# A change to a kernel

A Trainium2 kernel in raw Bass. Each change is traced through the code before it is run; then its result is given, and at the end why.

## The inputs

From the reference program:

~~~python
kernel_name = 'mk_xattn_ffn_d1_seqx_r4_8cfda9'
~~~

The reference program's inputs, by name, type and shape:

~~~text
x: float32 [32, 112, 256]
ctx_1024: float32 [32, 375, 256]
mask_1x1xSxS2_fk1: float32 [1, 1, 112, 375]
L0_xattn_wq_w: float32 [256, 256]
L0_xattn_wq_b: float32 [256]
L0_xattn_wk_w: float32 [256, 256]
L0_xattn_wk_b: float32 [256]
L0_xattn_wv_w: float32 [256, 256]
L0_xattn_wv_b: float32 [256]
L0_xattn_wo_w: float32 [256, 256]
L0_xattn_wo_b: float32 [256]
L0_ffn_rms_w: float32 [256]
L0_ffn_gate_w: float32 [8, 256]
L0_ffn_W1: float32 [8, 256, 1024]
L0_ffn_b1: float32 [8, 1024]
L0_ffn_W2: float32 [8, 1024, 256]
L0_ffn_b2: float32 [8, 256]
~~~

## The kernel

This version passes the check below. Parts that the changes do not touch are left out, as marked.

~~~python
from contextlib import ExitStack
import concourse.bass as bass
from concourse import mybir
ALU = mybir.AluOpType
ACT = mybir.ActivationFunctionType
F32 = mybir.dt.float32
F16 = mybir.dt.float16
BF16 = mybir.dt.bfloat16
I32 = mybir.dt.int32
U32 = mybir.dt.uint32
AX_X = mybir.AxisListType.X
AX_XY = mybir.AxisListType.XY
P = 128
B, T, D = 32, 112, 256
S, CHUNKS = 375, 3
KEYS = CHUNKS * P
ROWS = tuple(min(P, S - c * P) for c in range(CHUNKS))
H = 16
DH = D // H
DT = D // P
HPT = H // DT
VW = DH + 1
QUAD = 4
QUADS = H // QUAD
UNITS = QUADS * CHUNKS
QROWS = T // QUADS
PROB_BUFFERS = 6
NEG_BIG = -1e9
EXPERTS, F = 8, 1024
FT = F // P
FFN_TILES = (B * T + EXPERTS * (P - 1)) // P
DIRECT = B // 2
GROUPS = ((0, 0), (0, 1), (1, 0), (1, 1))
PAIRS = P // (2 * DH)
SCALE_K, SCALE_Q, SCALE_V = 64.0, 64.0, 64.0
SCALE_SCORES = SCALE_K * SCALE_Q
SCALE_W, SCALE_X = 256.0, 64.0
PASSES = ((0, 0), (0, 1), (1, 0))
NO_TOKEN = 8192
ROUNDER = 1.5 * 2.0 ** 23
DOUBLES, SINGLES = 13, FFN_TILES - 2 * 13
UNITS_FFN = DOUBLES + SINGLES
XS_BUFFERS, OUT_BUFFERS, H_BANKS = 8, 4, 4
BANK = 512
ARENA_B = 18960
W_CHUNK = EXPERTS * DT * F // B
LN_EPS, RMS_EPS = 1e-5, 1e-6
PEELED_FIRST, UNROLL = 4, 2
def unit_tiles(u):
    return (2 * u, 2 * u + 1) if u < DOUBLES else (u + DOUBLES,)
def unit_chunks(u):
    return range(4 * u, 4 * u + 4) if u < DOUBLES else range(2 * (u + DOUBLES), 2 * (u + DOUBLES) + 2)
def tiles_through(u):
    return unit_tiles(u)[-1] + 1
def chunks_through(u):
    return unit_chunks(u)[-1] + 1
class Step:
    def __init__(self, base, i=0, in_loop=False):
        self.base, self.i, self.in_loop = base, i, in_loop
    def batch(self, lag):
        return self.i * UNROLL + (self.base - lag) if self.in_loop else self.base - lag
    def exists(self, lag):
        return self.in_loop or 0 <= self.base - lag < B
    def parity(self, lag):
        return (self.base - lag) % 2
    def half(self, lag):
        return self.i + (self.base - lag) // 2 if self.in_loop else (self.base - lag) // 2
def run_steps(eng, body, first=PEELED_FIRST, turn=None):
    last = first + (B - 2 - first) // UNROLL * UNROLL
    for s in range(-1, first):
        body(Step(s))
    for start, stop in ((first, last),) if turn is None else ((first, turn), (turn, last)):
        with eng.Fori(0, (stop - start) // UNROLL) as i:
            for k in range(UNROLL):
                body(Step(start + k, i, True))
    for s in range(last, B + 3):
        body(Step(s))
def wait_count(eng, sem, value):
    if not isinstance(value, int) or value > 0:
        eng.wait_ge(sem, value)
def wait_apart(eng, sem, value, passed):
    if not isinstance(value, int) or value > 0:
        eng.wait_ge(sem, value)
        eng.sem_inc(passed, 1)
def build(nc, x, ctx, mask, wq, bq, wk, bk, wv, bv, wo, bo, rms_w, gate_w, w1, b1, w2, b2, out):
    rows = nc.dram_tensor("rows", [T, B, 2 * D], F32).ap()
    score_rows = nc.dram_tensor("score_rows", [T, B], F32).ap()
    w2_spill = nc.dram_tensor("w2_spill", [P, B - DIRECT, 2, W_CHUNK], F16).ap()
    q_spill = [nc.dram_tensor(f"q_spill{i}", [2, P, DT * 2 * T], F16).ap() for i in range(2)]
    k_spill = [nc.dram_tensor(f"k_spill{i}", [2, P, DT * KEYS], F16).ap() for i in range(2)]
    with ExitStack() as stack:
        def sb(name, shape, dt=F32):
            return stack.enter_context(nc.sbuf_tensor(name, shape, dt))
        def sem(name):
            return stack.enter_context(nc.semaphore(name))
# ... lines 96 to 99 left out
        def carve(which, parts, *shape):
            n = 1
            for d in shape:
                n *= d
            n += n % 2
            if which == "a" and used["a"] + n > arena_a.shape[1]:
                which = "b"
            at = used[which]
            used[which] += n
            arena = arena_a if which == "a" else arena_b
            assert used[which] <= arena.shape[1], (which, used)
            n = 1
            for d in shape:
                n *= d
            flat = arena[0:parts, at:at + n]
            if len(shape) == 1:
                return flat
            names = "abcd"[:len(shape)]
            return flat.rearrange(f"p ({' '.join(names)}) -> p {' '.join(names)}",
                                  **{k: v for k, v in zip(names, shape)})
        ident = sb("ident", [P, P])
# ... lines 121 to 124 left out
        earlier = sb("earlier", [P, 2, EXPERTS * (B + 1)], BF16)
# ... lines 126 to 146 left out
        mask_bias = carve("a", T, S)
        mask_keys = carve("a", P, QUADS * CHUNKS * P // 2).bitcast(BF16).rearrange("p (g c k) -> p g c k", g=QUADS, c=CHUNKS)
        pair_rows = carve("a", P, 2)
        pair_keep = carve("a", P, 2, T)
# ... lines 151 to 157 left out
        x_in = [carve("a", T, D) for _ in range(2)]
        x_tail = carve("a", T, D)
        x_res = [carve("a", T, D) for _ in range(2)]
        xn = carve("a", T, D)
        xnT = carve("a", P, DT, T)
        q_split = carve("a", P, DT * T).bitcast(F16).rearrange("p (s j t) -> p s j t", s=2, j=DT)
        q_parts = [carve("a", P, 2 * DT * T).bitcast(F16).rearrange("p (s j a t) -> p s j a t", s=2, j=DT, a=2)
                   for _ in range(2)]
        k_parts = [carve("a", P, DT * KEYS).bitcast(F16).rearrange("p (s j k) -> p s j k", s=2, j=DT) for _ in range(2)]
        q_stack_words = [carve("a", P, PAIRS * DT * T) for _ in range(2)]
        q_stack = [words.bitcast(F16).rearrange("p (r j a t) -> p r j a t", r=PAIRS, j=DT, a=2)
                   for words in q_stack_words]
        ctx_in = [carve("b", P, CHUNKS, D) for _ in range(2)]
        ctx_parts = [carve("b", P, DT * KEYS).bitcast(F16).rearrange("p (s j k) -> p s j k", s=2, j=DT)
                     for _ in range(2)]
        k_stack_words = [carve("a", P, PAIRS * DT * KEYS // 2) for _ in range(2)]
        k_stack = [words.bitcast(F16).rearrange("p (r j k) -> p r j k", r=PAIRS, j=DT) for words in k_stack_words]
        wv_in = q_stack_words[0][:, 0:DT * D].rearrange("p (t d) -> p t d", t=DT)
        wq_in, wk_in = [words[:, 0:DT * D].rearrange("p (t d) -> p t d", t=DT) for words in k_stack_words]
        b1_rows = k_stack_words[0][0:EXPERTS * FT, DT * D:DT * D + P]
        gw_rows = k_stack_words[1][0:EXPERTS, DT * D:DT * D + D]
        keep_diagonal = q_stack_words[1][0:T, 0:T]
        keep_ones = q_stack_words[1][0:T, T:T + P]
        v_aug = [carve("b", P, CHUNKS, H, VW) for _ in range(2)]
        mask_rows = q_stack_words[1][:, 2 * P:2 * P + KEYS]
        probsT = [carve("b" if i < 2 else "a", P, QUAD * T) for i in range(PROB_BUFFERS)]
        masked_scores = [carve("ab"[i], T, (S + 1) // 2).bitcast(BF16)[:, 0:S] for i in range(2)]
        maxima = carve("a", T, P)
# ... lines 186 to 247 left out
            "p (b n) -> p b n", b=B)[:, :, 0:FFN_TILES]
        in_tile_of = carve("b", T, B * FFN_TILES).bitcast(BF16).rearrange("p (b s n) -> p b s n", b=B, s=2)
        at_place = carve("b", T, B * P // 2).bitcast(BF16).rearrange("p (b q) -> p b q", b=B)
        found_b = carve("b", P, FFN_TILES)
        gather_f = carve("b", P, FFN_TILES)
        scatter_f = carve("b", P, FFN_TILES)
        empty_f = carve("b", P, FFN_TILES)
        unit_cmp = carve("b", 1, UNITS_FFN, EXPERTS)
        unit_sum = carve("b", 1, UNITS_FFN)
        ps = stack.enter_context(nc.psum_tensor("ps", [P, 8, 512], F32))
        scoreT_bank = [ps[:, c, :] for c in range(CHUNKS)]
        shared_bank = [ps[:, CHUNKS + r, :] for r in range(QUAD)]
        proj_bank, ctx_bank = shared_bank[0:2], shared_bank[1:3]
        tail_bank, route_bank, max_bank = shared_bank[2], shared_bank[3], scoreT_bank[CHUNKS - 1]
        out_bank = ps[:, 7, :]
        rank_bank, count_bank, token_bank = ps[:, 0, :], ps[:, 1, :], ps[:, 2, :]
        constants = sem("constants")
        const_dve = sem("const_dve")
        mask_ready = sem("mask_ready")
        weights_loaded = sem("weights_loaded")
        setup_pe = sem("setup_pe")
        setup_copied = sem("setup_copied")
        ctx_loaded = [sem("ctx_loaded0"), sem("ctx_loaded1")]
        x_loaded = [sem("x_loaded0"), sem("x_loaded1")]
        x_tail_loaded = sem("x_tail_loaded")
        mask_cleared = sem("mask_cleared")
        mask_loaded = sem("mask_loaded")
        ln1_stats = sem("ln1_stats")
        ln1_mean = sem("ln1_mean")
        ln1_var = sem("ln1_var")
        rstd_ready = sem("rstd_ready")
        xn_ready = sem("xn_ready")
        res_ready = sem("res_ready")
        ctxT_ready = sem("ctxT_ready")
        ctx_high_ready = sem("ctx_high_ready")
        ctx_low_ready = sem("ctx_low_ready")
        keys_ready = sem("keys_ready")
        k_high_ready = sem("k_high_ready")
        k_low_ready = sem("k_low_ready")
        values_ready = sem("values_ready")
        values_copied = sem("values_copied")
        xnT_ready = sem("xnT_ready")
        xnT_copied = sem("xnT_copied")
        queries_ready = sem("queries_ready")
        q_high_ready = sem("q_high_ready")
        q_low_ready = sem("q_low_ready")
        q_parts_ready = sem("q_parts_ready")
        weights_high_ready = sem("weights_high_ready")
# ... lines 296 to 353 left out
        score_loaded = [sem(f"score_loaded{i}") for i in range(XS_BUFFERS)]
        out_ready = sem("out_ready")
        out_stored = [sem(f"out_stored{i}") for i in range(OUT_BUFFERS)]
        dve_passed = sem("dve_passed")
        sp_passed = sem("sp_passed")
        pool_passed = sem("pool_passed")
        block = stack.enter_context(nc.Block())
        N_WEIGHTS = 12
        Q_MOVED, K_MOVED = 16 * len(GROUPS), 16 * len(GROUPS)
        N_CONST_POOL = 2
        N_CONST_DVE = 27
        N_SETUP_COPIED = 6
        CTX_LOADED = 16 * 2
        @block.sync
        def _(sp):
            def load_batch(b, parity):
                sp.dma_start(ctx_in[parity][:, 0:CHUNKS - 1], ctx[bass.ds(b, 1), 0:(CHUNKS - 1) * P].rearrange(
                    "o (c k) d -> k (o c) d", c=CHUNKS - 1)).then_inc(ctx_loaded[parity], 16)
                sp.dma_start(ctx_in[parity][0:ROWS[-1], CHUNKS - 1], ctx[bass.ds(b, 1), (CHUNKS - 1) * P:S].rearrange(
                    "o k d -> k (o d)")).then_inc(ctx_loaded[parity], 16)
                sp.dma_start(x_in[parity], x[bass.ds(b, 1)].rearrange(
                    "o t d -> t (o d)")).then_inc(x_loaded[parity], 16)
            sp.sem_inc(w2_spilled, 16)
            load_batch(0, 0)
            for dst, src in ((wk_in, wk), (wv_in, wv), (wq_in, wq), (wo_sb, wo)):
                sp.dma_start(dst, src.rearrange("(t p) n -> p t n", p=P)).then_inc(weights_loaded, 16)
            sp.dma_start(bv_cols, bv.rearrange("(t p) -> p t", p=P),
                         allow_slow_non_contiguous=True).then_inc(weights_loaded, 16)
            sp.dma_start(mask_bias, mask.rearrange("a b t s -> (a b t) s")).then_inc(weights_loaded, 16)
            sp.dma_start(bvo, bo.partition_broadcast(T)).then_inc(weights_loaded, 16)
            sp.dma_start(rms_cols, rms_w.rearrange("(t p) -> p t", p=P),
                         allow_slow_non_contiguous=True).then_inc(weights_loaded, 16)
# ... lines 386 to 392 left out
            def step(st):
                if st.exists(0):
                    b, par = st.batch(0), st.parity(0)
                    wait_apart(sp, scoresT_ready, UNITS * (b - 1) if st.in_loop or b > 1 else 0, sp_passed)
                    wait_apart(sp, k_spilled, 16 * (b + 1), sp_passed)
                    for g, (part, _) in enumerate(GROUPS):
                        sp.dma_start(k_stack[par][32 * g:32 * g + 32].rearrange("p r j k -> p r (j k)"),
                                     k_spill[par][part].rearrange("(r i) n -> i r n", r=PAIRS)
                                     ).then_inc(k_stacked[par], 16)
                    wait_apart(sp, q_spilled, 16 * (b + 1), sp_passed)
                    for g, (_, part) in enumerate(GROUPS):
                        sp.dma_start(q_stack[par][32 * g:32 * g + 32].rearrange("p r j a t -> p r (j a t)"),
                                     q_spill[par][part].rearrange("(r i) n -> i r n", r=PAIRS)
                                     ).then_inc(q_stacked[par], 16)
                if st.exists(0) and st.exists(-2):
                    wait_apart(sp, ctxT_ready, DT * (st.batch(0) + 1), sp_passed)
                    wait_apart(sp, xn_ready, st.batch(0) + 1, sp_passed)
                    load_batch(st.batch(-2), st.parity(-2))
                if st.exists(1):
                    b = st.batch(1)
                    wait_apart(sp, res_ready, b, sp_passed)
                    sp.dma_start(x_tail, x[bass.ds(b, 1)].rearrange("o t d -> t (o d)")).then_inc(x_tail_loaded, 16)
                    if st.base - 1 >= DIRECT:
                        wait_apart(sp, w2_split_ready, b + 1, sp_passed)
                        sp.dma_start(w2_spill[:, bass.ds(b - DIRECT, 1), :, :].rearrange("p o s n -> p s (o n)"),
                                     w2_split).then_inc(w2_spilled, 16)
                if st.exists(-1):
                    b, par = st.batch(-1), st.parity(-1)
                    wait_apart(sp, w2_split_ready, b - 1 if st.in_loop or b > 1 else 0, sp_passed)
                    cols = slice(par * W_CHUNK, (par + 1) * W_CHUNK)
                    sp.dma_start(w_in[0][par], w1.rearrange("e (t p) f -> (e t) p f", p=P)[
                        bass.ds(st.half(-1), 1), :, cols].rearrange("o p f -> p (o f)")).then_inc(w_staged[par], 16)
                    sp.dma_start(w_in[1][par].rearrange("p (f d) -> p f d", d=D),
                                 w2.rearrange("e (f p) d -> (e f) p d", p=P)[
                        bass.ds(b * (W_CHUNK // D), W_CHUNK // D)].rearrange("f p d -> p f d")
                                 ).then_inc(w_staged[par], 16)
                    wait_apart(sp, k_stacked[par], K_MOVED * st.half(-1), sp_passed)
                    wait_apart(sp, k_low_ready, DT * (b + 1), sp_passed)
                    sp.dma_start(k_spill[par].rearrange("s p n -> p s n"),
                                 k_parts[par].rearrange("p s j k -> p s (j k)")).then_inc(k_spilled, 16)
                    wait_apart(sp, q_stacked[par], Q_MOVED * st.half(-1), sp_passed)
                    wait_apart(sp, q_parts_ready, 2 * (b + 1), sp_passed)
                    sp.dma_start(q_spill[par].rearrange("s p n -> p s n"),
                                 q_parts[par].rearrange("p s j a t -> p s (j a t)")).then_inc(q_spilled, 16)
                if st.exists(3):
                    wait_apart(sp, centred_ready, st.batch(3) + 1, sp_passed)
                    sp.dma_start(rows[:, bass.ds(st.batch(3), 1), :].rearrange("t o d -> t (o d)"),
                                 row_tile[st.parity(3)]).then_inc(rows_spilled[st.parity(3)], 16)
# ... lines 441 to 460 left out
        def _(pool):
            pool.memset(ident[:, :], 0.0).then_inc(constants, 1)
            pool.wait_ge(constants, 1)
            pool.affine_select(out=ident[:, :], in_=ident[:, :], compare_op=ALU.not_equal, fill=1.0,
# ... lines 465 to 467 left out
            def queries_rstd(b):
                wait_count(pool, xn_ready, b)
                pool.wait_ge(ln1_mean, b + 1)
                pool.tensor_tensor(var1, mv1[:, 1:2], eps_ln, ALU.add).then_inc(ln1_var, 1)
                pool.wait_ge(ln1_var, b + 1)
                pool.tensor_tensor(rstd, var1, minus_half, ALU.pow).then_inc(rstd_ready, 1)
            def split_w1(st):
# ... lines 475 to 477 left out
                scale = w1_scale[:, bass.ds(st.half(0), 1)].to_broadcast([P, W_CHUNK])
                pool.wait_ge(w_staged[par], 32 * (st.half(0) + 1))
                wait_apart(pool, w2_split_ready, b, pool_passed)
                pool.tensor_tensor(w_scaled, w_in[0][par], scale, ALU.mult).then_inc(w1_scaled, 1)
# ... lines 482 to 497 left out
            def mask_queries(st):
                b, par = st.batch(-1), st.parity(-1)
                wait_count(pool, q_spilled, 16 * (b - 1) if st.in_loop or b > 1 else 0)
                wait_count(pool, scores_ready, QUADS * (b - 1) if st.in_loop or b > 1 else 0)
                rows = pair_keep.unsqueeze(1).to_broadcast([P, DT, 2, T])
                for part in range(2):
                    pool.wait_ge(q_low_ready if part else q_high_ready, DT * (b + 1))
                    pool.tensor_tensor(q_parts[par][:, part], q_split[:, part].unsqueeze(2).to_broadcast([P, DT, 2, T]),
                                       rows, ALU.mult).then_inc(q_parts_ready, 1)
            def residual(st):
                b, par = st.batch(1), st.parity(1)
                pool.wait_ge(x_tail_loaded, 16 * (b + 1))
                wait_count(pool, x1_ready, b - 1 if st.in_loop or b > 1 else 0)
                pool.tensor_tensor(x_res[par], x_tail, bvo, ALU.add).then_inc(res_ready, 1)
            def routed_factor(st):
                b = st.batch(2)
                wait_count(pool, centred_ready, b)
                pool.wait_ge(ln2_mean, b + 1)
                pool.tensor_tensor(var2, mv2[:, 1:2], eps_two, ALU.add).then_inc(ln2_var, 1)
                pool.wait_ge(ln2_var, b + 1)
                pool.tensor_tensor(ln2, var2, minus_half, ALU.pow).then_inc(ln2_rstd, 1)
            def route_constants():
                done = [0]
                def then(instruction):
                    done[0] += 1
                    instruction.then_inc(route_const, 1)
                    pool.wait_ge(route_const, done[0])
                def numbers(dst, pattern, base=0, per_partition=0):
                    parts, n = dst.shape[0], 1
                    for d in dst.shape[1:]:
                        n *= d
                    stage = w_scaled[0:parts, 0:n].bitcast(I32)
                    if len(dst.shape) == 3:
                        stage = stage.rearrange("p (a b) -> p a b", a=dst.shape[1])
                    then(pool.iota(stage, pattern=pattern, base=base, channel_multiplier=per_partition))
                    then(pool.tensor_copy(dst, stage))
# ... lines 534 to 589 left out
            def token(t, which):
                return bass.IndirectOffsetOnAxis(ap=tokens[:, t, which:which + 1], axis=0)
# ... lines 592 to 602 left out
            def scatter(t):
                pool.wait_ge(out_ready, t + 1)
                pool.indirect_dma_start(out=out.rearrange("b t d -> (b t) d"), out_offset=token(t, 1),
                                        in_=out_rows[t % OUT_BUFFERS], in_offset=None, bounds_check=B * T - 1,
                                        oob_is_err=False).then_inc(out_stored[t % OUT_BUFFERS], 16)
# ... lines 608 to 613 left out
        def _(act):
# ... lines 615 to 619 left out
            for t in range(DT):
                nc.scalar.activation(gw_sb[:, t], tail_bank[:, t * EXPERTS:(t + 1) * EXPERTS], ACT.Copy,
                                     scale=rms_cols[:, t:t + 1]).then_inc(setup_copied, 1)
            nc.scalar.activation(b1_sb[:, :, :].rearrange("p e f -> p (e f)"),
                                 tail_bank[:, DT * EXPERTS:DT * EXPERTS + EXPERTS * FT], ACT.Copy
                                 ).then_inc(setup_copied, 1)
            def exponentials(st, quad, chunks):
                b = st.batch(1)
                wait_count(act, pv_done, QUADS * b + quad - 1)
                for c in chunks:
                    n, u = ROWS[c], CHUNKS * quad + c
                    act.wait_ge(scoresT_ready, UNITS * b + u + 1)
                    nc.scalar.activation(probsT[u % PROB_BUFFERS][0:n], scoreT_bank[c][0:n, 0:QUAD * T], ACT.Exp,
                                         scale=1.0 / SCALE_SCORES).then_inc(probs_ready, 1)
            def context_high(b, par, j):
                act.wait_ge(ctxT_ready, DT * b + j + 1)
                wait_count(act, values_ready, 2 * (b - 1) if not isinstance(b, int) or b > 1 else 0)
                nc.scalar.activation(ctx_parts[par][:, 0, j, 0:S], ctx_bank[j][:, 0:S], ACT.Copy
                                     ).then_inc(ctx_high_ready, 1)
            def keys_high(b, par, j):
                act.wait_ge(keys_ready, DT * b + j + 1)
                wait_count(act, k_spilled, 16 * (b - 1) if not isinstance(b, int) or b > 1 else 0)
                wait_count(act, scores_ready, QUADS * (b - 1) if not isinstance(b, int) or b > 1 else 0)
                nc.scalar.activation(k_parts[par][:, 0, j, 0:S], proj_bank[j][:, 0:S], ACT.Identity,
                                     bias=bk_sb[:, j:j + 1]).then_inc(k_high_ready, 1)
            def queries_high(b):
                act.wait_ge(queries_ready, b + 1)
                wait_count(act, q_parts_ready, 2 * b)
                for j in range(DT):
                    nc.scalar.activation(q_split[:, 0, j], proj_bank[0][:, j * T:(j + 1) * T], ACT.Identity,
                                         bias=bq_sb[:, j:j + 1]).then_inc(q_high_ready, 1)
            def copy_values(b, par, i):
                act.wait_ge(values_ready, 2 * b + i + 1)
                wait_count(act, pv_done, QUADS * (b - 1) if not isinstance(b, int) or b > 1 else 0)
                n, rows = (2, P) if i == 0 else (1, ROWS[-1])
                nc.scalar.activation(v_aug[par][0:rows, 2 * i:2 * i + n, :, 0:DH],
                                     proj_bank[1 - i][0:rows, 0:n * D].rearrange("p (c h d) -> p c h d", c=n, h=H),
                                     ACT.Copy, scale=1.0 / SCALE_V).then_inc(values_copied, 1)
            def copy_heads(st):
                b = st.batch(2)
                act.wait_ge(pv_done, QUADS * (b + 1))
                wait_count(act, heads_ready, b)
                nc.scalar.activation(oT, out_bank[:, 0:4 * T].rearrange("p (g t) -> p g t", g=4),
                                     ACT.Copy).then_inc(out_copied, 1)
            def copy_queries_in(b):
                act.wait_ge(xnT_ready, b + 1)
                wait_count(act, queries_ready, b)
                nc.scalar.activation(xnT, proj_bank[0][:, 0:DT * T].rearrange("p (j t) -> p j t", j=DT),
                                     ACT.Copy).then_inc(xnT_copied, 1)
            def copy_attention(st):
                b = st.batch(2)
                act.wait_ge(attT_ready, b + 1)
                wait_count(act, wo_ready, b)
                nc.scalar.activation(attT, tail_bank[:, 0:DT * T].rearrange("p (j t) -> p j t", j=DT),
                                     ACT.Copy).then_inc(attT_copied, 1)
            def copy_routed(st):
                b = st.batch(3)
                act.wait_ge(xrT_ready, b + 1)
                wait_count(act, gate_ready, b)
                nc.scalar.activation(xrT, route_bank[:, 0:DT * T].rearrange("p (j t) -> p j t", j=DT),
                                     ACT.Copy).then_inc(xrT_copied, 1)
            def copy_gate(st):
                b = st.batch(3)
                act.wait_ge(gate_ready, b + 1)
                nc.scalar.activation(gate_logits[:, bass.ds(b, 1), :].rearrange("p o e -> p (o e)"),
                                     route_bank[0:T, 0:EXPERTS], ACT.Copy).then_inc(gate_copied, 1)
            def step(st):
                if st.exists(2):
# ... lines 688 to 704 left out
                if st.exists(1):
                    exponentials(st, 2, (0, 1, 2))
                if st.exists(-1):
                    queries_high(st.batch(-1))
                if st.exists(3):
                    copy_routed(st)
                if st.exists(1):
                    exponentials(st, 3, (0, 1, 2))
                if st.exists(0):
                    copy_values(st.batch(0), st.parity(0), 1)
                if st.exists(-2):
                    for j in range(DT):
                        context_high(st.batch(-2), st.parity(-2), j)
                if st.exists(3):
                    copy_gate(st)
            for j in range(DT):
                context_high(0, 0, j)
            run_steps(act, step)
            act.wait_ge(logits_centred, 1)
            nc.scalar.activation(gate_exp, gate_exp, ACT.Exp).then_inc(gate_exp_ready, 1)
            def rows_high(u):
                n = P * len(unit_tiles(u))
                act.wait_ge(xsT_ready, u + 1)
                if u >= 2:
                    act.wait_ge(h_ready, chunks_through(u - 2))
                nc.scalar.activation(x_parts[u % 2][:, 0, :, 0:n], ps[:, 0, 0:DT * n].rearrange("p (j t) -> p j t", j=DT),
                                     ACT.Copy, scale=SCALE_X).then_inc(x_high_ready, 1)
            def activate(u):
                n = P * len(unit_tiles(u))
                e = act.value_load(unit_expert[0:1, u:u + 1], min_val=0, max_val=EXPERTS - 1)
                for q, g in enumerate(unit_chunks(u)):
# ... lines 736 to 738 left out
                    for i in range(BANK // n):
                        last = nc.scalar.activation(
                            h_act[g % H_BANKS][:, i * n:(i + 1) * n], ps[:, 1 + g % H_BANKS, i * n:(i + 1) * n], ACT.Silu,
                            bias=b1_sb[:, bass.ds(e, 1), q * (BANK // n) + i], scale=1.0 / (SCALE_W * SCALE_X))
                    last.then_inc(h_activated, 1)
            act.wait_ge(route, N_ROUTE)
# ... lines 745 to 750 left out
        def _(pe):
            pe.wait_ge(constants, N_CONST_POOL)
            pe.wait_ge(weights_loaded, 16 * N_WEIGHTS)
            for j in range(DT):
                mm = pe.transpose(tail_bank[:, j * EXPERTS:(j + 1) * EXPERTS], gw_rows[:, j * P:(j + 1) * P],
                                  ident[0:EXPERTS, 0:EXPERTS])
            mm = pe.transpose(tail_bank[:, DT * EXPERTS:DT * EXPERTS + EXPERTS * FT], b1_rows,
                              ident[0:EXPERTS * FT, 0:EXPERTS * FT])
            mm.then_inc(setup_pe, 1)
            pe.wait_ge(const_dve, N_CONST_DVE)
            for j in range(DT):
                mm = pe.matmul(proj_bank[0][0:T, 0:D], bv_rep[:, j, :], wo_sb[:, j, :], start=j == 0, stop=j == DT - 1)
            mm.then_inc(setup_pe, 1)
            pe.matmul(proj_bank[1][:, 0:T], keep_ones, keep_diagonal, start=True, stop=True).then_inc(setup_pe, 1)
            pe.wait_ge(setup_copied, N_SETUP_COPIED)
            def bank_free(st, quad, r):
                if st.exists(0):
                    pe.wait_ge(max_ready, H * st.batch(0) + QUAD * quad + r + 1)
            def scores(st, quad):
                b, par = st.batch(0), st.parity(0)
                j, a = quad // 2, quad % 2
                if quad == 0:
                    pe.wait_ge(q_parts_ready, 2 * b + 1)
                    pe.wait_ge(k_low_ready, DT * (b + 1))
                    wait_count(pe, values_copied, 2 * b)
                    if st.exists(-1):
                        pe.wait_ge(ctx_low_ready, DT * (b + 2))
                    if st.exists(4):
                        wait_count(pe, gate_copied, st.batch(3))
                elif quad == 1:
                    if st.exists(-1):
                        pe.wait_ge(k_low_ready, DT * (b + 2))
                    if st.exists(2):
                        pe.wait_ge(att_ready, st.batch(2) + 1)
                elif quad == 2:
                    if st.exists(-1):
                        pe.wait_ge(xnT_copied, b + 2)
                    pe.wait_ge(values_copied, 2 * b + 1)
                    if st.exists(2):
                        pe.wait_ge(attT_copied, st.batch(2) + 1)
                else:
                    if st.exists(-1):
                        pe.wait_ge(q_low_ready, DT * (b + 2))
                    if st.exists(2):
                        pe.wait_ge(x1_ready, st.batch(2) + 1)
# ... lines 796 to 803 left out
            def transpose_maxima(st):
                pe.wait_ge(max_ready, H * (st.batch(0) + 1))
                if st.exists(1):
                    pe.wait_ge(probs_ready, UNITS * (st.batch(1) + 1))
                pe.transpose(max_bank[:, 0:T], maxima, ident[0:T, 0:T]).then_inc(maxT_ready, 1)
            def scores_transposed(st, quad, chunks):
                b, par = st.batch(1), st.parity(1)
                if quad == 0 and 0 in chunks:
                    pe.wait_ge(max_rows_ready, b + 1)
                    pe.wait_ge(q_stacked[par], Q_MOVED * (st.half(1) + 1))
                    pe.wait_ge(k_stacked[par], K_MOVED * (st.half(1) + 1))
                for c in chunks:
                    u = CHUNKS * quad + c
                    wait_count(pe, probs_ready, UNITS * b + u - (CHUNKS - 1))
                    bank = scoreT_bank[c]
                    pe.matmul(bank[:, 0:QUAD * T], mask_keys[:, quad, c, :],
                              max_rows[par].rearrange("p h t -> p (h t)"), start=True, stop=False)
                    for i in range(2):
                        j, r = quad // 2, (2 * quad + i) % PAIRS
                        mm = pe.matmul(bank[:, 2 * i * T:2 * (i + 1) * T], k_stack[par][:, r, j, c * P:(c + 1) * P],
                                       q_stack[par][:, r, j].rearrange("p a t -> p (a t)"), start=False, stop=i == 1)
                    mm.then_inc(scoresT_ready, 1)
            def values(st, lag, quad):
                b, par = st.batch(lag), st.parity(lag)
                if quad == 0:
                    pe.wait_ge(values_copied, 2 * (b + 1))
                    wait_count(pe, out_copied, b)
                for c in range(CHUNKS):
                    n, u = ROWS[c], CHUNKS * quad + c
                    pe.wait_ge(probs_ready, UNITS * b + u + 1)
                    for r in range(QUAD):
                        mm = pe.matmul(out_bank[32 * r:32 * r + VW, quad * T:(quad + 1) * T],
                                       v_aug[par][0:n, c, QUAD * quad + r, :],
                                       probsT[u % PROB_BUFFERS][0:n, r * T:(r + 1) * T],
                                       start=c == 0, stop=c == CHUNKS - 1)
                mm.then_inc(pv_done, 1)
            def transpose_context(b, par, half, j):
                pe.wait_ge(ctx_loaded[par], CTX_LOADED * (half + 1))
                if j == 0:
                    wait_count(pe, k_low_ready, DT * b)
                for c in range(CHUNKS):
                    n = ROWS[c]
                    mm = pe.transpose(ctx_bank[j][:, c * P:c * P + n], ctx_in[par][0:n, c, j * P:(j + 1) * P],
                                      ident[0:n, 0:n])
                mm.then_inc(ctxT_ready, 1)
            def project_keys(st, j):
                b, par = st.batch(-1), st.parity(-1)
                bank_free(st, 0, j)
                if j == 0:
                    pe.wait_ge(ctx_low_ready, DT * (b + 1))
                for k in range(DT):
                    for n, (w_part, c_part) in enumerate(PASSES):
                        mm = pe.matmul(proj_bank[j][:, 0:S], wk_parts[:, w_part, k, j * P:(j + 1) * P],
                                       ctx_parts[par][:, c_part, k, 0:S], start=k == 0 and n == 0,
                                       stop=k == DT - 1 and n == len(PASSES) - 1)
                mm.then_inc(keys_ready, 1)
            def project_values(st, c):
                b, par = st.batch(0), st.parity(0)
                if c == 0:
                    bank_free(st, 1, 1)
                elif c == CHUNKS - 1:
                    bank_free(st, 3, 0)
                bank = proj_bank[1] if c < CHUNKS - 1 else proj_bank[0]
                for k in range(DT):
                    for n, (w_part, c_part) in enumerate(PASSES):
                        mm = pe.matmul(bank[:, (c % 2) * D:(c % 2 + 1) * D],
                                       ctx_parts[par][:, c_part, k, c * P:(c + 1) * P], wv_parts[:, w_part, k, :],
                                       start=k == 0 and n == 0, stop=k == DT - 1 and n == len(PASSES) - 1)
                if c > 0:
                    mm.then_inc(values_ready, 1)
            def transpose_queries(st):
                b = st.batch(-1)
                bank_free(st, 1, 0)
                pe.wait_ge(k_low_ready, DT * b + 1)
                pe.wait_ge(xn_ready, b + 1)
                for j in range(DT):
                    mm = pe.transpose(proj_bank[0][:, j * T:(j + 1) * T], xn[:, j * P:(j + 1) * P], ident[0:T, 0:T])
                mm.then_inc(xnT_ready, 1)
            def project_queries(st):
                b = st.batch(-1)
                bank_free(st, 2, 0)
                pe.wait_ge(xnT_copied, b + 1)
                for j in range(DT):
                    for k in range(DT):
                        mm = pe.matmul(proj_bank[0][:, j * T:(j + 1) * T], wq_sb[:, k, j * P:(j + 1) * P],
                                       xnT[:, k, :], start=k == 0, stop=k == DT - 1)
                mm.then_inc(queries_ready, 1)
            def transpose_heads(st):
                b = st.batch(2)
                bank_free(st, 0, 2)
                wait_count(pe, x1_ready, b)
                pe.wait_ge(out_copied, b + 1)
                for g in range(4):
                    mm = pe.transpose(tail_bank[0:T, g * P:(g + 1) * P], oT[:, g, :], ident[:, :])
                mm.then_inc(heads_ready, 1)
            def transpose_attention(st):
                bank_free(st, 1, 2)
                pe.wait_ge(att_ready, st.batch(2) + 1)
                for j in range(DT):
                    mm = pe.transpose(tail_bank[:, j * T:(j + 1) * T], att[:, j * P:(j + 1) * P], ident[0:T, 0:T])
                mm.then_inc(attT_ready, 1)
            def project_attention(st):
                bank_free(st, 2, 2)
                pe.wait_ge(attT_copied, st.batch(2) + 1)
                for j in range(DT):
                    mm = pe.matmul(tail_bank[0:T, 0:D], attT[:, j, :], wo_sb[:, j, :],
                                   start=j == 0, stop=j == DT - 1)
                mm.then_inc(wo_ready, 1)
            def transpose_routed(st):
                b = st.batch(3)
                bank_free(st, 2, 3)
                wait_count(pe, gate_copied, b)
                pe.wait_ge(centred_ready, b + 1)
                for j in range(DT):
                    mm = pe.transpose(route_bank[:, j * T:(j + 1) * T], row_tile[st.parity(3)][:, j * P:(j + 1) * P],
                                      ident[0:T, 0:T])
                mm.then_inc(xrT_ready, 1)
            def gate(st):
                b = st.batch(3)
                bank_free(st, 3, 3)
                pe.wait_ge(xrT_copied, b + 1)
                for j in range(DT):
                    mm = pe.matmul(route_bank[0:T, 0:EXPERTS], xrT[:, j, :], gw_sb[:, j, :],
                                   start=j == 0, stop=j == DT - 1)
                mm.then_inc(gate_ready, 1)
            def step(st):
# ... lines 930 to 971 left out
                if st.exists(3):
                    transpose_routed(st)
                if st.exists(1):
                    scores_transposed(st, 3, (0,))
                if st.exists(1):
                    values(st, 1, 2)
                if st.exists(0):
                    scores(st, 3)
                if st.exists(1):
                    scores_transposed(st, 3, (1, 2))
                if st.exists(0):
                    project_values(st, 2)
                if st.exists(-2):
                    for j in range(DT):
                        bank_free(st, 3, 1 + j)
                        transpose_context(st.batch(-2), st.parity(-2), st.half(-2), j)
                if st.exists(3):
                    gate(st)
                if st.exists(0):
                    transpose_maxima(st)
            for j in range(DT):
                transpose_context(0, 0, 0, j)
            run_steps(pe, step)
            pe.wait_ge(route_const, N_ROUTE_CONST)
            pe.wait_ge(route, R_ONEHOT)
            for c in range(2):
                mm = pe.matmul(count_bank[:, c * T:(c + 1) * T],
                               onehot[:, EXPERTS // 2 * c:EXPERTS // 2 * (c + 1), :].rearrange("p e b -> p (e b)"),
                               ones[:, :], start=True, stop=True)
            mm.then_inc(counts_ready, 1)
            pe.wait_ge(route, R_COUNTS)
            for c in range(2):
                pe.matmul(rank_bank[0:T, 0:EXPERTS * (B + 1)], batch_counts[:, c, :], earlier[:, c, :],
                          start=c == 0, stop=False)
# ... lines 1006 to 1074 left out
        def _(dve):
# ... lines 1076 to 1086 left out
            for par in range(2):
                dve.memset(ctx_parts[par][:, :, :, S:KEYS].rearrange("p s j k -> p (s j) k"), 0.0).then_inc(const_dve, 1)
                dve.memset(k_parts[par][:, :, :, S:KEYS].rearrange("p s j k -> p (s j) k"), 0.0).then_inc(const_dve, 1)
            dve.wait_ge(weights_loaded, 16 * N_WEIGHTS)
# ... lines 1091 to 1112 left out
            dve.wait_ge(mask_ready, 2)
            nc.vector.tensor_scalar(keep_diagonal, ident[0:T, 0:T], row_keep, None, ALU.mult).then_inc(const_dve, 1)
            nc.vector.tensor_scalar(mask_bias, mask_bias, NEG_BIG, SCALE_SCORES, ALU.mult, ALU.mult
                                    ).then_inc(mask_ready, 1)
# ... lines 1117 to 1122 left out
            for g in range(QUADS):
                first = slice(32 * g, 32 * g + QUAD)
                dve.memset(mask_keys[first, g].rearrange("p c k -> p (c k)"), 1.0).then_inc(mask_ready, 1)
                nc.vector.tensor_copy(head_rows[first], ident[first, 32 * g:32 * g + QUAD]).then_inc(mask_ready, 1)
                nc.vector.tensor_copy(maxima[:, 32 * g + QUAD:32 * (g + 1)], ident[0:T, QROWS * g:QROWS * (g + 1)]
                                      ).then_inc(const_dve, 1)
            dve.wait_ge(setup_pe, 3)
            nc.vector.tensor_tensor(bvo, proj_bank[0][0:T, 0:D], bvo, ALU.add).then_inc(setup_copied, 1)
            for a in range(2):
                nc.vector.tensor_scalar(pair_keep[:, a], proj_bank[1][:, 0:T], pair_rows[:, a:a + 1], None, ALU.mult
                                        ).then_inc(setup_copied, 1)
            dve.wait_ge(mask_ready, 3 + 3 * QUADS)
            def context_low(b, par, j):
                dve.wait_ge(ctx_high_ready, DT * b + j + 1)
                nc.vector.tensor_tensor(ctx_parts[par][:, 1, j, 0:S], ctx_bank[j][:, 0:S], ctx_parts[par][:, 0, j, 0:S],
                                        ALU.subtract).then_inc(ctx_low_ready, 1)
            def keys_low(b, par, j):
                dve.wait_ge(k_high_ready, DT * b + j + 1)
                nc.vector.scalar_tensor_tensor(
                    out=k_parts[par][:, 1, j, 0:S], in0=proj_bank[j][:, 0:S], scalar=bk_sb[:, j:j + 1],
                    in1=k_parts[par][:, 0, j, 0:S], op0=ALU.add, op1=ALU.subtract).then_inc(k_low_ready, 1)
            def queries_low(b):
                dve.wait_ge(q_high_ready, DT * (b + 1))
                for j in range(DT):
                    nc.vector.scalar_tensor_tensor(
                        out=q_split[:, 1, j], in0=proj_bank[0][:, j * T:(j + 1) * T], scalar=bq_sb[:, j:j + 1],
                        in1=q_split[:, 0, j], op0=ALU.add, op1=ALU.subtract).then_inc(q_low_ready, 1)
            def queries_stats(b, parity, half):
                dve.wait_ge(x_loaded[parity], 16 * (half + 1))
                nc.vector.bn_stats(st1, x_in[parity]).then_inc(ln1_stats, 1)
                wait_apart(dve, ln1_stats, b + 1, dve_passed)
                nc.vector.bn_aggr(mv1, st1).then_inc(ln1_mean, 1)
# ... lines 1155 to 1170 left out
            def spread_maxima(st):
                b, par = st.batch(0), st.parity(0)
                wait_count(dve, scoresT_ready, UNITS * (b - 1) if st.in_loop or b > 1 else 0)
                dve.wait_ge(maxT_ready, b + 1)
                nc.vector.tensor_tensor(max_rows[par], max_bank[:, 0:T].unsqueeze(1).to_broadcast([P, QUAD, T]),
                                        head_rows.unsqueeze(2).to_broadcast([P, QUAD, T]), ALU.mult
                                        ).then_inc(max_rows_ready, 1)
            def normalize_queries(b, par):
                wait_count(dve, xnT_ready, b)
                dve.wait_ge(rstd_ready, b + 1)
                nc.vector.tensor_scalar(xn, x_in[par], mv1[:, 0:1], rstd[:, 0:1], ALU.subtract,
                                        ALU.mult).then_inc(xn_ready, 1)
            def centre(st):
                b, par = st.batch(3), st.parity(3)
                dve.wait_ge(ln2_rstd, b + 1)
                nc.vector.tensor_scalar(row_tile[par][:, 0:D], row_tile[par][:, D:], mv2[:, 0:1], ln2, ALU.subtract,
                                        ALU.mult).then_inc(centred_ready, 1)
            def divide_heads(st):
                b = st.batch(2)
                heads = tail_bank[0:T, :].rearrange("p (h w) -> p h w", w=32)
                dve.wait_ge(heads_ready, b + 1)
                nc.vector.reciprocal(rden, heads[:, :, DH]).then_inc(rden_ready, 1)
                dve.wait_ge(rden_ready, b + 1)
                nc.vector.tensor_tensor(att.rearrange("p (h d) -> p h d", h=H), heads[:, :, 0:DH],
                                        rden.unsqueeze(2).to_broadcast([T, H, DH]), ALU.mult
                                        ).then_inc(att_ready, 1)
            def add_residual(st):
                b, par = st.batch(2), st.parity(2)
                dve.wait_ge(wo_ready, b + 1)
                dve.wait_ge(res_ready, b + 1)
                wait_count(dve, rows_spilled[par], 16 * st.half(2))
                nc.vector.tensor_tensor(row_tile[par][:, D:], tail_bank[0:T, 0:D], x_res[par], ALU.add).then_inc(x1_ready, 1)
                dve.wait_ge(x1_ready, b + 1)
                nc.vector.bn_stats(st2, row_tile[par][:, D:]).then_inc(ln2_stats, 1)
                wait_apart(dve, ln2_stats, b + 1, dve_passed)
                nc.vector.bn_aggr(mv2, st2).then_inc(ln2_mean, 1)
# ... lines 1207 to 1242 left out
            def link(instruction):
                done[0] += 1
                instruction.then_inc(route, 1)
                dve.wait_ge(route, done[0])
            def over_experts(ap):
                return ap.unsqueeze(1).to_broadcast([T, EXPERTS, B])
# ... lines 1249 to 1328 left out
            def rows_low(u):
                n = P * len(unit_tiles(u))
                dve.wait_ge(x_high_ready, u + 1)
                nc.vector.scalar_tensor_tensor(
                    out=x_parts[u % 2][:, 1, :, 0:n], in0=ps[:, 0, 0:DT * n].rearrange("p (j t) -> p j t", j=DT),
                    scalar=SCALE_X, in1=x_parts[u % 2][:, 0, :, 0:n], op0=ALU.mult, op1=ALU.subtract
                    ).then_inc(x_low_ready, 1)
# ... lines 1336 to 1367 left out
R_MAX, R_ONEHOT, R_COUNTS, R_TILES, R_TOKENS, N_ROUTE = 1, 5, 6, 37, 43, 48
N_ROUTE_CONST = 38
_INS = ["x", "ctx_1024", "mask_1x1xSxS2_fk1", "L0_xattn_wq_w", "L0_xattn_wq_b", "L0_xattn_wk_w", "L0_xattn_wk_b",
        "L0_xattn_wv_w", "L0_xattn_wv_b", "L0_xattn_wo_w", "L0_xattn_wo_b", "L0_ffn_rms_w", "L0_ffn_gate_w",
        "L0_ffn_W1", "L0_ffn_b1", "L0_ffn_W2", "L0_ffn_b2"]
def kernel(**inputs):
    import numpy as np
    import concourse.bacc as bacc
    from concourse.bass_utils import run_bass_kernel_spmd
    nc = bacc.Bacc("TRN2", target_bir_lowering=False, num_devices=1)
    arrays, args = {}, []
    for name in _INS:
        a = np.ascontiguousarray(inputs[name])
        arrays[f"in_{name}"] = a
        args.append(nc.dram_tensor(f"in_{name}", a.shape, mybir.dt.from_np(a.dtype), kind="ExternalInput").ap())
    out = nc.dram_tensor("out", (B, T, D), F32, kind="ExternalOutput").ap()
    build(nc, *args, out)
    r = run_bass_kernel_spmd(nc, [arrays], core_ids=[0])
    return r.results[0]["out"]
~~~

## The check

Each version is built for the chip and then run in the instruction-level simulator with its race detector on. The run must end, and the outputs must be finite and agree with the reference within bounds. A version can fail by a data race, a semaphore race, a deadlock, NaN or inf, wrong values, a read of memory that it has not written, or a refusal by the build. The simulator fills memory that was never written with NaN and refuses most reads of bytes that still belong to an earlier tile.

## Change 1, to the kernel above

~~~diff
--- before.py
+++ after.py
@@ -167,7 +167,7 @@
         q_stack_words = [carve("a", P, PAIRS * DT * T) for _ in range(2)]
         q_stack = [words.bitcast(F16).rearrange("p (r j a t) -> p r j a t", r=PAIRS, j=DT, a=2)
                    for words in q_stack_words]
-        ctx_in = [carve("b", P, CHUNKS, D) for _ in range(2)]
+        ctx_in = [carve("b", P, DT, S) for _ in range(2)]
         ctx_parts = [carve("b", P, DT * KEYS).bitcast(F16).rearrange("p (s j k) -> p s j k", s=2, j=DT)
                      for _ in range(2)]
         k_stack_words = [carve("a", P, PAIRS * DT * KEYS // 2) for _ in range(2)]
@@ -257,7 +257,7 @@
         ps = stack.enter_context(nc.psum_tensor("ps", [P, 8, 512], F32))
         scoreT_bank = [ps[:, c, :] for c in range(CHUNKS)]
         shared_bank = [ps[:, CHUNKS + r, :] for r in range(QUAD)]
-        proj_bank, ctx_bank = shared_bank[0:2], shared_bank[1:3]
+        proj_bank = shared_bank[0:2]
         tail_bank, route_bank, max_bank = shared_bank[2], shared_bank[3], scoreT_bank[CHUNKS - 1]
         out_bank = ps[:, 7, :]
         rank_bank, count_bank, token_bank = ps[:, 0, :], ps[:, 1, :], ps[:, 2, :]
@@ -278,7 +278,6 @@
         rstd_ready = sem("rstd_ready")
         xn_ready = sem("xn_ready")
         res_ready = sem("res_ready")
-        ctxT_ready = sem("ctxT_ready")
         ctx_high_ready = sem("ctx_high_ready")
         ctx_low_ready = sem("ctx_low_ready")
         keys_ready = sem("keys_ready")
@@ -363,14 +362,11 @@
         N_CONST_POOL = 2
         N_CONST_DVE = 27
         N_SETUP_COPIED = 6
-        CTX_LOADED = 16 * 2
         @block.sync
         def _(sp):
             def load_batch(b, parity):
-                sp.dma_start(ctx_in[parity][:, 0:CHUNKS - 1], ctx[bass.ds(b, 1), 0:(CHUNKS - 1) * P].rearrange(
-                    "o (c k) d -> k (o c) d", c=CHUNKS - 1)).then_inc(ctx_loaded[parity], 16)
-                sp.dma_start(ctx_in[parity][0:ROWS[-1], CHUNKS - 1], ctx[bass.ds(b, 1), (CHUNKS - 1) * P:S].rearrange(
-                    "o k d -> k (o d)")).then_inc(ctx_loaded[parity], 16)
+                sp.dma_start(ctx_in[parity], ctx[bass.ds(b, 1)].rearrange("o (j p) s -> p (o j) s", p=P)
+                             ).then_inc(ctx_loaded[parity], 16)
                 sp.dma_start(x_in[parity], x[bass.ds(b, 1)].rearrange(
                     "o t d -> t (o d)")).then_inc(x_loaded[parity], 16)
             sp.sem_inc(w2_spilled, 16)
@@ -405,7 +401,7 @@
                                      q_spill[par][part].rearrange("(r i) n -> i r n", r=PAIRS)
                                      ).then_inc(q_stacked[par], 16)
                 if st.exists(0) and st.exists(-2):
-                    wait_apart(sp, ctxT_ready, DT * (st.batch(0) + 1), sp_passed)
+                    wait_apart(sp, ctx_low_ready, DT * (st.batch(0) + 1), sp_passed)
                     wait_apart(sp, xn_ready, st.batch(0) + 1, sp_passed)
                     load_batch(st.batch(-2), st.parity(-2))
                 if st.exists(1):
@@ -631,10 +627,10 @@
                     act.wait_ge(scoresT_ready, UNITS * b + u + 1)
                     nc.scalar.activation(probsT[u % PROB_BUFFERS][0:n], scoreT_bank[c][0:n, 0:QUAD * T], ACT.Exp,
                                          scale=1.0 / SCALE_SCORES).then_inc(probs_ready, 1)
-            def context_high(b, par, j):
-                act.wait_ge(ctxT_ready, DT * b + j + 1)
+            def context_high(b, par, half, j):
+                act.wait_ge(ctx_loaded[par], 16 * (half + 1))
                 wait_count(act, values_ready, 2 * (b - 1) if not isinstance(b, int) or b > 1 else 0)
-                nc.scalar.activation(ctx_parts[par][:, 0, j, 0:S], ctx_bank[j][:, 0:S], ACT.Copy
+                nc.scalar.activation(ctx_parts[par][:, 0, j, 0:S], ctx_in[par][:, j], ACT.Copy
                                      ).then_inc(ctx_high_ready, 1)
             def keys_high(b, par, j):
                 act.wait_ge(keys_ready, DT * b + j + 1)
@@ -714,11 +710,11 @@
                     copy_values(st.batch(0), st.parity(0), 1)
                 if st.exists(-2):
                     for j in range(DT):
-                        context_high(st.batch(-2), st.parity(-2), j)
+                        context_high(st.batch(-2), st.parity(-2), st.half(-2), j)
                 if st.exists(3):
                     copy_gate(st)
             for j in range(DT):
-                context_high(0, 0, j)
+                context_high(0, 0, 0, j)
             run_steps(act, step)
             act.wait_ge(logits_centred, 1)
             nc.scalar.activation(gate_exp, gate_exp, ACT.Exp).then_inc(gate_exp_ready, 1)
@@ -773,8 +769,6 @@
                     pe.wait_ge(q_parts_ready, 2 * b + 1)
                     pe.wait_ge(k_low_ready, DT * (b + 1))
                     wait_count(pe, values_copied, 2 * b)
-                    if st.exists(-1):
-                        pe.wait_ge(ctx_low_ready, DT * (b + 2))
                     if st.exists(4):
                         wait_count(pe, gate_copied, st.batch(3))
                 elif quad == 1:
@@ -837,15 +831,6 @@
                                        probsT[u % PROB_BUFFERS][0:n, r * T:(r + 1) * T],
                                        start=c == 0, stop=c == CHUNKS - 1)
                 mm.then_inc(pv_done, 1)
-            def transpose_context(b, par, half, j):
-                pe.wait_ge(ctx_loaded[par], CTX_LOADED * (half + 1))
-                if j == 0:
-                    wait_count(pe, k_low_ready, DT * b)
-                for c in range(CHUNKS):
-                    n = ROWS[c]
-                    mm = pe.transpose(ctx_bank[j][:, c * P:c * P + n], ctx_in[par][0:n, c, j * P:(j + 1) * P],
-                                      ident[0:n, 0:n])
-                mm.then_inc(ctxT_ready, 1)
             def project_keys(st, j):
                 b, par = st.batch(-1), st.parity(-1)
                 bank_free(st, 0, j)
@@ -981,16 +966,10 @@
                     scores_transposed(st, 3, (1, 2))
                 if st.exists(0):
                     project_values(st, 2)
-                if st.exists(-2):
-                    for j in range(DT):
-                        bank_free(st, 3, 1 + j)
-                        transpose_context(st.batch(-2), st.parity(-2), st.half(-2), j)
                 if st.exists(3):
                     gate(st)
                 if st.exists(0):
                     transpose_maxima(st)
-            for j in range(DT):
-                transpose_context(0, 0, 0, j)
             run_steps(pe, step)
             pe.wait_ge(route_const, N_ROUTE_CONST)
             pe.wait_ge(route, R_ONEHOT)
@@ -1134,7 +1113,7 @@
             dve.wait_ge(mask_ready, 3 + 3 * QUADS)
             def context_low(b, par, j):
                 dve.wait_ge(ctx_high_ready, DT * b + j + 1)
-                nc.vector.tensor_tensor(ctx_parts[par][:, 1, j, 0:S], ctx_bank[j][:, 0:S], ctx_parts[par][:, 0, j, 0:S],
+                nc.vector.tensor_tensor(ctx_parts[par][:, 1, j, 0:S], ctx_in[par][:, j], ctx_parts[par][:, 0, j, 0:S],
                                         ALU.subtract).then_inc(ctx_low_ready, 1)
             def keys_low(b, par, j):
                 dve.wait_ge(k_high_ready, DT * b + j + 1)
@@ -1377,7 +1356,7 @@
     nc = bacc.Bacc("TRN2", target_bir_lowering=False, num_devices=1)
     arrays, args = {}, []
     for name in _INS:
-        a = np.ascontiguousarray(inputs[name])
+        a = np.ascontiguousarray(inputs[name].transpose(0, 2, 1) if name == "ctx_1024" else inputs[name])
         arrays[f"in_{name}"] = a
         args.append(nc.dram_tensor(f"in_{name}", a.shape, mybir.dt.from_np(a.dtype), kind="ExternalInput").ap())
     out = nc.dram_tensor("out", (B, T, D), F32, kind="ExternalOutput").ap()
~~~

### Trace

1. Hunks in order.
 - `ctx_in`: [P, 3, 256] becomes [P, 2, 375] in arena b.
 - `ctx_bank` (shared banks 1 and 2), `ctxT_ready` and `CTX_LOADED` are deleted.
 - `load_batch`: two ctx DMAs become one, 16 per batch on `ctx_loaded[parity]`.
 - SP's reload wait moves from `ctxT_ready` to `ctx_low_ready`.
 - `context_high` gains `half`, waits on `ctx_loaded`, and reads `ctx_in`. Both call sites change.
 - `scores` quad 0 loses `pe.wait_ge(ctx_low_ready, DT * (b + 2))`.
 - `transpose_context` and its two call sites go, with the waits on `ctx_loaded`, `k_low_ready` (DT*b), and `bank_free(st, 3, 1 + j)`.
 - `context_low` reads `ctx_in`.
 - The host transposes ctx to [32, 256, 375].

2. Shapes and space. Each `ctx_in` holds 750 words where it held 768, and both are even, so arena b shrinks by 36 words. The source `"o (j p) s -> p (o j) s"` gives [128, 2, 375] with a contiguous last dim, and dim 0 carries the partitions. Row d = j*128 + p lands at partition p, block j. The old transpose put column j*128 + p of ctx on that same partition, so the values match. All 375 columns are written by the load, so no unwritten word is read.

3. Operands. ACT reads fp32 SBUF [128, 375] and writes F16 SBUF. DVE takes two SBUF inputs, both starting at partition 0, hence the same quadrant. Both instructions are legal.

4. Does the load count match? Batch 0 needs `ctx_loaded[0]` >= 16, batch 2 needs 32, and batch 6 at the first loop step (base 4, lag -2) has half i + 3, so 64. One DMA per batch gives exactly those. Could two loads be in flight on one semaphore? Batch s+2 is issued after `ctx_low_ready` >= 2(s+1), meaning batch s low is done, which followed batch s high, which followed its load. So they cannot.

5. Could the reload overwrite a reader? At step 0, SP waits for `ctx_low_ready` >= 2, then writes `ctx_in[0]`. Both DVE reads of batch 0 are complete, and each waited on the ACT read through `ctx_high_ready`. At s = 29, the last reload, the wait is 60 for batch 29, and the chain is the same. DVE's view of the DMA data also passes through ACT's wait and `ctx_high_ready`.

6. Is `ctx_parts[par]` safe? ACT still waits for `values_ready` >= 2(b-1) before batch b, which covers the value projections of batch b-2. Batches 0 and 1 are first uses. The padding memsets touch only columns S:KEYS. PE reads after `const_dve` and `ctx_low_ready` >= DT*(b+1) in `project_keys`, which remains.

7. Deadlock? ACT waits for the load of batch s+2 at the end of step s. SP issues it in step s after spills of batch s and scoresT of batch s-2. PE needed the same load at the same step before. `ctx_low_ready` for batch s comes from step s-2, so the new SP wait looks backwards only. No cycle appears.

8. Now the removed PE waits, bank by bank. Banks 1 and 2 of `shared_bank` lose a writer and two readers. For a middle step b = 10, quad 0 still waits for `k_low_ready` >= 22 and `values_copied` >= 20, so the key and value reads of banks 0 and 1 are done. `transpose_maxima` of step 9 waited for `max_ready` >= 160, covering every maximum of all four banks. Bank 2's attention output was read before `x1_ready`, waited at quad 3 of step 9. Bank 3 is covered by `gate_copied`. These close.

9. Bank 0 has further readers, among them `queries_low` on DVE, `in0=proj_bank[0][:, j * T:(j + 1) * T]`. What orders the next quad 0 write after it? For batch 10 it is quad 3 of step 9: `pe.wait_ge(q_low_ready, DT * (b + 2))` = 22. That line lies inside `scores`, which needs batch(0) to exist.

10. Take the first trip. Step -1 projects the queries of batch 0 into bank 0, ACT reads it in `queries_high(0)`, then DVE reads it in `queries_low(0)`. No `scores` runs at step -1, so no PE wait on `q_low_ready` >= 2 occurs there. Step 0 quad 0 then waits:
 - `q_parts_ready` >= 2*0 + 1 = 1. Pool's part 0 waits for `q_high_ready` only; part 1 is the one waiting for `q_low_ready`. One increment does not imply low.
 - `k_low_ready` >= 2. DVE's `keys_low(0)` comes before the query projection can even start, since `transpose_queries` needs bank 0 free of keys.
 - `values_copied` and `gate_copied`: none at b = 0.

11. What covered it before? Quad 0 waited for `ctx_low_ready` >= DT*(0 + 2) = 4, batch 1's low parts, a DVE instruction of step -1. ACT runs `queries_high(0)` before `context_high(1)`, and DVE, a strict FIFO queue, presumably has `queries_low(0)` before `context_low(1)`; DVE's step order is left out. In that order the count 4 implied that bank 0 had been read. Both this wait and the transposes that preceded it are gone.

12. Can another printed line close it? `bank_free` at b = 0 asks for maxima that follow quad 0. SP's spill waits for `q_parts_ready` >= 2, but PE's `scores` does not wait on that spill. `ctx_low_ready` >= 4 is next waited by PE in `project_keys` of batch 1 at step 0, whose bank 0 part needs `max_ready` >= 1, so it follows the first scores. The bodies of `scores` (eight lines) and of the PE `step` (start) are left out. `bank_free`'s count of H*b + QUAD*quad + r + 1 per r indicates that score r goes to `shared_bank[r]`, so r = 0 writes bank 0.

13. Timing: DVE's two short reads and Pool's part 0 mask both start at `q_high_ready` = 2. The reads may end first in practice, but no semaphore says so. The Trainium skill's PSUM page makes TensorE writing while VectorE reads one bank and quadrant a collision, and it asks for a semaphore guard per bank.

14. Weighing. The loads, counts, values and space all close. The one open pair is TensorE's first score write into shared bank 0 at step 0 against DVE's `queries_low(0)` read of it, met very early in the run. It needs the hidden lines to contain no further wait. The forecast is a data race on that PSUM bank; the residual doubt is those hidden lines.

Verdict before the run: it fails with a data race (chance of passing: 24 in 100).

### Result

The version failed with a data race.

~~~text
PsumBankConflict: PSUM bank conflict (core 0): PE WRITE(ps) and the earlier DVE READ(ps) both use PSUM bank 3, partitions 0-31, and nothing orders them: the earlier instruction is DVE instruction #61 and engine PE is only synchronized with DVE instructions through #58.
Prior Instruction I-15148 : DVE TensorScalarPtr out=[dt.float16@arena_w_set+30188:[[32768, 128], [1, 112]]] in=[dt.float32@ps_set+1648:[[4096, 128], [1, 112]], dt.float32@arena_w_set+10257:[[16384, 128], [1, 1]], dt.float16@arena_w_set+29964:[[32768, 128], [1, 112]]] op0=AluOpType.add reverse0=False op1=AluOpType.subtract reverse1=False apply_transpose=False is_tensor_scalar_addr=False is_scalar_tensor_tensor=True is_tensor_tensor_scan=False negate_second_output=False  update:S[q_low_ready]++1
Current Instruction I-4339 :  PE Matmult wait:S[k_low_ready]>=2 out=[dt.float32@ps_set+1536:[[4096, 112], [1, 375]]] in=[dt.float16@arena_b_set:[[37920, 32], [1, 375]], dt.float16@arena_w_set+30300:[[32768, 32], [1, 112]]] start_tensor_calc=True stop_tensor_calc=True tile_size=(32, 128) tile_position=(0, 0) 
~~~

## Trying a fix

Steps 10 and 14 found it. PE's output at ps_set+1536 is bank 3, `shared_bank[0]`; DVE #61, reading ps_set+1648, is `queries_low(0)` with j = 1. PE is synchronized only through #58. Quad 0 needs its own `q_low_ready` wait, not the removed context wait.

~~~diff
--- before.py
+++ after.py
@@ -768,4 +768,5 @@
                 if quad == 0:
                     pe.wait_ge(q_parts_ready, 2 * b + 1)
+                    pe.wait_ge(q_low_ready, DT * (b + 1))
                     pe.wait_ge(k_low_ready, DT * (b + 1))
                     wait_count(pe, values_copied, 2 * b)
~~~

At step 0 the new wait needs `q_low_ready` >= 2, which both reads of `queries_low(0)` supply, and each follows ACT's read. Those reads need nothing from step 0, so no cycle appears. From step 1 on, quad 3 of the step before already waited for the same count. The remaining risk is an ordering hidden by this first message, in left-out lines or where later tiles reuse the arena; the printed waits close otherwise. Chance of passing: 85 in 100.

The patched version passed the check.

The run confirms that the added `q_low_ready` wait orders the reported pair and that no second fault had hidden behind it; the patched version was not run on a chip. The patch cures the fault. From step 1 on the wait asks for a count that quad 3 of the previous step already waited for, so it adds new order only at step 0. The change is kept whole, and no other printed place needs mending.

## Why change 1 failed

Before the change, `pe.wait_ge(ctx_low_ready, DT * (b + 2))` in quad 0 of `scores` protected the first score write. It was written for another buffer, but through DVE's in-order queue it also covered `queries_low(0)`. The deciding rule is the Trainium skill's PSUM rule: different engines must be kept apart per bank and quadrant. A chip is exposed too, since an overlap raises `PSUM_COLLISION` with wrong read data. Whether the two overlap there is not run.

The trace in hindsight. The cause found is the real one. Steps 10 and 11 decided it.

Step 10 overstates one point: "DVE's `keys_low(0)` comes before the query projection can even start". The printed wait in `transpose_queries` is `DT * b + 1` = 1, which proves only j = 0. What the finding needs is that j = 1 also comes before `queries_low(0)` in DVE's queue, whose order is left out. The message shows this: the waits that PE had passed, `k_low_ready` >= 2 among them, reach only through DVE #58, and the read is #61.

Step 11 guessed DVE's step order and step 12 inferred that score r = 0 writes `shared_bank[0]`, both about lines that are left out. The message settles the bank (1536 / 512 = 3) and that no hidden wait orders the pair. The first kernel's pass agrees with the order that step 11 presumed. The patched version's pass supports the closures of steps 2 to 9.

To carry over. When a change removes a wait, check which earlier reads and writes it also covered, on the signalling engine's in-order queue and through the waits of that queue, above all on the first trip, where the steady-state wait of the previous step has not run.
